# A change to a kernel

A Trainium2 kernel in raw Bass. Each change is traced through the code before it is run; then its result is given, and at the end why.

## The kernel

This version passes the check below. Parts that the changes do not touch are left out, as marked.

~~~python
import concourse.bass as bass
from concourse import mybir
from contextlib import ExitStack
fp32 = mybir.dt.float32
bf16 = mybir.dt.bfloat16
i32 = mybir.dt.int32
u8 = mybir.dt.uint8
ALU = mybir.AluOpType
ACT = mybir.ActivationFunctionType
AX = mybir.AxisListType
DVE_ENGINE = [mybir.EngineType.DVE]
PE_ENGINE = [mybir.EngineType.PE]
P = 128
D = 128
# ... lines 15 to 23 left out
NTP = NT + 1
NP = NTP * P
LAST = N - (NT - 1) * P
EJ = -(-E // P)
ELAST = E - (P - 1) * EJ
SU = 16
EJP = -(-EJ // SU) * SU
NCH = -(-(EJ + NT) // 16) * 16
CQ = 4
NQ = NCH // CQ
RING = 4
SLOTS = P * NCH
# ... lines 36 to 39 left out
def sweep(eng, stages, tiles=None, count=NQ, straight=False):
# ... lines 41 to 55 left out
    if straight:
# ... lines 57 to 63 left out
def gnn_resnorm_kernel(nc, x_in, src_in, dst_in, type_in, rfeat, relw, loopw,
# ... lines 65 to 67 left out
    with ctx:
        def sb(name, shape, dt, where=ctx):
            return where.enter_context(nc.sbuf_tensor(name, shape, dt))
        def sem(name, where=None):
            if where is None:
                return ctx.enter_context(nc.semaphore(name))
            where.sems.append(nc.alloc_semaphore(name))
            return where.sems[-1]
        class Phase(ExitStack):
            def __init__(self):
                super().__init__()
                self.sems = []
            def __exit__(self, *exc):
                if self.sems and exc[0] is None:
                    nc.clear_and_free_semaphores(self.sems)
                    nc.all_engine_barrier()
                return super().__exit__(*exc)
        s_tick = sem("waits_taken")
        ps = ctx.enter_context(nc.psum_tensor("ps", [P, 8, 512], fp32))
# ... lines 87 to 89 left out
        k1_tab = nc.dram_tensor("k1_tab", [P, NCH, HEADS * F1 + HEADS], fp32, kind="Internal").ap()
        x3_tab = nc.dram_tensor("x3_tab", [NP, D], fp32, kind="Internal").ap()
        zo_tab = nc.dram_tensor("zo_tab", [P, NCH, ZW], fp32, kind="Internal").ap()
        hb_tab = nc.dram_tensor("hb_tab", [P, NCH, 2 * P], u8, kind="Internal").ap()
        rec_tab = nc.dram_tensor("rec_tab", [SLOTS + P * EJP, 4], i32, kind="Internal").ap()
        dl_tab = nc.dram_tensor("dl_tab", [NCH, P], bf16, kind="Internal").ap()
        x_sb = sb("x_sb", [P, NTP, D], fp32)
        ident = sb("ident", [P, P], fp32)
        ident_b = sb("ident_b", [P, P], bf16)
        lane = sb("lane", [P, P], fp32)
        part = sb("part", [P, 1], fp32)
        src_row = sb("src_row", [P, NCH], i32)
        chunk_tile = sb("chunk_tile", [1, NCH], i32)
        pair_tile = sb("pair_tile", [1, NPAIR], i32)
        pair_at = sb("pair_at", [1, NPAIR], i32)
        pair_ok = sb("pair_ok", [P, NPAIR, 2], fp32)
        early = ctx.enter_context(ExitStack())
        y_row = sb("y_row", [P, NCH], i32, early)
        dl_f = sb("dl_f", [P, NCH], fp32, early)
        with Phase() as ph:
# ... lines 110 to 118 left out
            row_i = sb("row_i", [P, EJP], i32, ph)
            pay = sb("pay", [P, EJP, 4], i32, ph)
# ... lines 121 to 126 left out
            src_e = sb("src_e", [P, EJP], i32, ph)
            dst_e = sb("dst_e", [P, EJP], i32, ph)
            typ_e = sb("typ_e", [P, EJP], i32, ph)
# ... lines 130 to 133 left out
            tmp_i = sb("tmp_i", [P, EJP], i32, ph)
# ... lines 135 to 141 left out
            nch_i = sb("nch_i", [P, NT], i32, ph)
            ends = sb("ends", [P, NT], fp32, ph)
            end_col = sb("end_col", [NT, 1], fp32, ph)
            chunk_no = sb("chunk_no", [NT, NCH], fp32, ph)
            past = sb("past", [NT, NCH], fp32, ph)
            npr_f = sb("npr_f", [P, NT], fp32, ph)
            npr_i = sb("npr_i", [P, NT], i32, ph)
# ... lines 149 to 186 left out
            s_y = sem("y_products", ph)
# ... lines 188 to 199 left out
            with nc.Block() as block:
                @block.sync
                def _(sp):
# ... lines 203 to 213 left out
                    for c in range(2):
                        sp.dma_start(rec_tab[0:SLOTS, :].rearrange("(p c) w -> p c w", p=P)
                                     [:, c * (NCH // 2):(c + 1) * (NCH // 2), :],
                                     pay[:, 0:NCH // 2, :]).then_inc(s_blank, 16)
# ... lines 218 to 235 left out
                def _(pool):
                    nc.gpsimd.iota(lane[:], pattern=[[1, P]], base=0, channel_multiplier=0,
# ... lines 238 to 242 left out
                    nc.gpsimd.iota(chunk_no[:], pattern=[[1, NCH]], base=0, channel_multiplier=0,
                                   allow_small_or_imprecise_dtypes=True).then_inc(s_iota, 1)
                    pool.wait_ge(s_blank, 32)
                    for j in range(EJ):
# ... lines 247 to 250 left out
                        nc.gpsimd.indirect_dma_start(
                            out=rec_tab, out_offset=bass.IndirectOffsetOnAxis(ap=row_i[:, j:j + 1], axis=0),
# ... lines 253 to 255 left out
                def _(dve):
# ... lines 257 to 266 left out
                    v.memset(pay[:, 0:NCH // 2, 1:2], NT * P).then_inc(s_blank_made, 1)
                    v.memset(pay[:, 0:NCH // 2, 2:3], -1).then_inc(s_blank_made, 1)
# ... lines 269 to 280 left out
                    link(v.tensor_scalar(tri[:], lane[:], part[:, 0:1], None, ALU.is_gt))
                    v.nop().then_inc(s_id, 1)
                    link(v.tensor_scalar(ident[:], lane[:], part[:, 0:1], None, ALU.is_equal))
                    v.nop().then_inc(s_id, 1)
                    link(v.tensor_copy(ident_b[:], ident[:]))
# ... lines 286 to 314 left out
                    def rows(a, b):
# ... lines 316 to 321 left out
                        link(v.scalar_tensor_tensor(out=rank[:, w], in0=tmp_f[:, w], scalar=float(NCH),
                                                    in1=rank[:, w], op0=ALU.mult, op1=ALU.add))
                        link(v.tensor_scalar(tmp_f[:, w], tile_b[:, w], float(NT), None, ALU.is_ge))
                        link(v.scalar_tensor_tensor(out=tmp_f[:, w], in0=own_row[:, w], scalar=float(SLOTS),
# ... lines 326 to 347 left out
                    rows(0, CUT)
# ... lines 349 to 358 left out
                    rows(CUT, EJP)
# ... lines 360 to 363 left out
                    for c in range(2):
                        h = slice(c * NCH // 2, (c + 1) * NCH // 2)
                        dve.wait_ge(s_tile, c + 1)
                        link(v.tensor_copy(chunk_tile[0:1, h], ps[0:1, 4 + c, 0:NCH // 2]))
# ... lines 368 to 386 left out
                    link(v.tensor_scalar(pair_at[:], pair_tmp[:], float(NCH - 2), None, ALU.min))
# ... lines 388 to 391 left out
                    for m in range(GROUPS):
                        dve.wait_ge(s_y, m + 1)
# ... lines 394 to 400 left out
                def _(act):
                    for t in range(NA):
                        act.wait_ge(s_hot, t + 1)
                        if t:
                            act.wait_ge(s_cnt_a, t)
                        nc.scalar.activation(junk[:], eq[:, t, :], ACT.Copy, accum_out=cnt[:, t:t + 1])\
                          .then_inc(s_cnt_a, 1)
                    for m in range(XG):
                        a, b = 4 * m, min(4 * m + 4, NTP)
                        act.wait_ge(s_xtp, m + 1)
                        nc.scalar.activation(x_t[:, a * P:b * P], ps[:, 6 + m % 2, 0:(b - a) * P], ACT.Copy)\
                          .then_inc(s_xt, 1)
                @block.tensor
                def _(pe):
# ... lines 415 to 422 left out
                    for m in range(XG):
# ... lines 424 to 426 left out
                        for t in range(a, b):
                            last = nc.tensor.transpose(ps[:, 6 + m % 2, (t - a) * P:(t - a + 1) * P],
                                                       x_sb[:, t, :], ident[:])
# ... lines 430 to 435 left out
                    for c in range(2):
                        nc.tensor.matmul(ps[0:1, 4 + c, 0:NCH // 2], onesf[0:NT, 0:1],
                                         past[:, c * NCH // 2:(c + 1) * NCH // 2], start=True, stop=True)\
# ... lines 439 to 444 left out
                    nc.tensor.matmul(ps[0:1, 7, 0:NPAIR], onesf[0:NT, 0:1], pair_past[:, 0:NPAIR],
                                     start=True, stop=True)
                    nc.tensor.matmul(ps[:, 0, 0:NPAIR + 1], odd_rows[:], pair_past[:], start=True, stop=True)\
                      .then_inc(s_pt, 1)
                    pe.wait_ge(s_free, 1)
                    pe.wait_ge(s_w, 48)
                    for m in range(GROUPS):
                        if m >= 2:
                            pe.wait_ge(s_yc, m - 1)
                        for k in range(UN):
                            t, g = divmod(UN * m + k, GRP)
# ... lines 456 to 498 stand in the diff
                    pool.wait_ge(s_free, q - (RING - 1))
                for c in range(CQ):
                    nc.gpsimd.indirect_dma_start(
                        out=ring[:, s, c, 0:width], out_offset=None, in_=table,
                        in_offset=bass.IndirectOffsetOnAxis(ap=rows[:, q * CQ + c:q * CQ + c + 1], axis=0))\
                      .then_inc(s_gath[s], 16)
            return gather
        def gathered(q, s):
            if isinstance(q, int):
                return (q // RING + 1) * 16 * CQ
# ... lines 509 to 540 left out
        lane_ps = ps[:, 7, 0:P]
# ... lines 542 to 545 left out
        def hot_quad(q, out_ap, op=ALU.is_equal):
            return nc.vector.tensor_tensor(
                out_ap, lane_ps.unsqueeze(1).broadcast_to([P, CQ, P]),
                dl_f[:, bass.ds(q * CQ, CQ)].unsqueeze(2).broadcast_to([P, CQ, P]), op)
# ... lines 550 to 584 left out
        acc = sb("acc", [P, NTP, HEADS * F1 + HEADS], fp32, acc0)
        with Phase() as ph:
            W = D + 1
            ring = sb("ring_0", [P, RING, CQ, W], fp32, ph)
            hots = sb("hots_0", [P, RING, CQ, P], fp32, ph)
            dl_b = sb("dl_b_0", [P, RING, CQ * P], bf16, ph)
            bytes_0 = sb("hot_bytes_0", [P, RING, CQ, 2 * P], u8, ph)
            s_byt = sem("hot_bytes_made_0", ph)
            s_bst = [sem(f"hot_bytes_stored_0_{s}", ph) for s in range(RING)]
            s_ini = sem("acc_cleared_0", ph)
            s_gath = [sem(f"gathered_0_{s}", ph) for s in range(RING)]
            s_hot = sem("hot_0", ph)
# ... lines 597 to 607 stand in the diff
                        sp.dma_start(dl_b[:, s, :], dl_tab.rearrange("(q c) e -> q (c e)", c=CQ)[bass.ds(q, 1), :]
                                     .broadcast_to([P, CQ * P])).then_inc(s_dl[s], 16)
                    def keep_bytes(q, s):
                        sp.wait_ge(s_byt, q * 2 + 2)
                        sp.dma_start(zo_tab[:, bass.ds(q * CQ, CQ), D:ZW], bytes_0[:, s].bitcast(fp32))\
                          .then_inc(s_bst[s], 16)
                        sp.dma_start(hb_tab[:, bass.ds(q * CQ, CQ), :], bytes_0[:, s]).then_inc(s_bst[s], 16)
                    sweep(sp, [(2, targets), (0, keep_bytes)], straight=True)
                    for s in range(RING):
# ... lines 617 to 630 stand in the diff
                            dve.wait_ge(s_sum, q - (RING - 1))
                        hot_quad(q, hots[:, s]).then_inc(s_hot, 1)
                    def hot_bytes(q, s):
                        dve.wait_ge(s_dl[s], loaded(q, s))
                        if not isinstance(q, int) or q >= RING:
                            dve.wait_ge(s_bst[s], 2 * (loaded(q, s) - 16))
                        nc.vector.tensor_scalar(bytes_0[:, s, :, 0:P],
                                                dl_b[:, s, :].rearrange("p (c e) -> p c e", e=P),
                                                part[:, 0:1], None, ALU.is_equal).then_inc(s_byt, 1)
                        hot_quad(q, bytes_0[:, s, :, P:2 * P]).then_inc(s_byt, 1)
                    tiles = TilesAhead(DVE_ENGINE)
                    def add(q, s):
                        dve.wait_ge(s_sum, q + 1)
                        if not isinstance(q, int) or q >= 1:
                            dve.wait_ge(s_acc, q * CQ)
                        for c in range(CQ):
                            a = acc[:, bass.ds(tiles[q, c], 1), 0:W].rearrange("p t w -> p (t w)")
                            ins = nc.vector.tensor_tensor(a, sum_of(s, c), a, ALU.add)
                            ins.then_inc(s_acc, 1)
                            if c < CQ - 1:
                                dve.wait_ge(s_acc, q * CQ + (c + 1))
                    sweep(dve, [(1, hot), (0, add), (0, hot_bytes),
# ... lines 653 to 658 stand in the diff
                        if not isinstance(q, int) or q >= 2:
                            pe.wait_ge(s_acc, (q - 1) * CQ)
                        for c in range(CQ):
                            last = nc.tensor.matmul(sum_of(s, c), hots[:, s, c, :], ring[:, s, c, :],
                                                    start=True, stop=True)
                        last.then_inc(s_sum, 1)
                    sweep(pe, [(0, total)], straight=True)
        def split_bf16(link, exact, parts, rest):
            v = nc.vector
            link(v.tensor_copy(parts(0), exact))
            link(v.tensor_tensor(rest, exact, parts(0), ALU.subtract))
# ... lines 670 to 676 left out
        def dense_layer(name, ph, first, k, f, fc_in, fc_b, h_b, w_in, s_in, d_in, skip_in, skip_b,
# ... lines 678 to 681 left out
            RS = 3
            turn_a, made_a, turn_b = ((0, 1), (2, 3), (4, 5)) if first else ((0, 1, 2, 3), (4, 5), (6, 7))
            made_b = (6, 7, 0, 1, 2, 3) if first else (0, 1, 2, 3, 4, 5)
            feats = acc[:, :, 0:k * D]
# ... lines 686 to 691 left out
            rows = sb(f"rows_{name}", [P, RS, 4, hf + 2 * HEADS], fp32, ph)
# ... lines 693 to 715 left out
            s_c = sem(f"products_added_{name}", ph)
# ... lines 717 to 730 left out
            with nc.Block() as block:
                @block.sync
                def _(sp):
# ... lines 734 to 745 left out
                    for g, (a, b) in enumerate(FOURS):
                        sp.wait_ge(s_rows, b)
                        sp.dma_start(tab[:, a:b, 0:hf + HEADS], rows[:, g % RS, 0:b - a, 0:hf + HEADS])\
# ... lines 749 to 757 left out
                def _(dve):
                    v = nc.vector
                    link = linker(dve, s_l)
                    if first:
                        v.tensor_scalar(den[:, :, 0], acc[:, :, D], 1.0, None, ALU.max).then_inc(s_deg, 1)
                        dve.wait_ge(s_fc, 16)
                        v.tensor_tensor(fc[:, 0, :], fc[:, 0, :], ident[:], ALU.add).then_inc(s_wr, 1)
                        dve.wait_ge(s_rt, 1)
                        link(v.reciprocal(den[:], den[:]))
                    else:
                        link(v.reciprocal(den[:], acc[:, :, k * D:k * D + HEADS]))
                    for a, b in PIECES:
                        if first:
                            v.tensor_tensor(feats[:, a:b, :], acc[:, a:b, 0:D],
                                            den[:, a:b, :].broadcast_to([P, b - a, D]), ALU.mult).then_inc(s_h, 1)
                        else:
                            v.tensor_tensor(feats[:, a:b, :].rearrange("p t (h f) -> p t h f", h=HEADS),
                                            acc[:, a:b, 0:k * D].rearrange("p t (h f) -> p t h f", h=HEADS),
# ... lines 776 to 784 left out
                    def add(g):
# ... lines 786 to 788 left out
                        if first:
                            v.scalar_tensor_tensor(out=x_sb[:, a:b, :], in0=made, scalar=0.0, in1=x_sb[:, a:b, :],
                                                   op0=ALU.max, op1=ALU.add).then_inc(s_c, 1)
                        else:
                            v.tensor_tensor(x_sb[:, a:b, :], made, x_sb[:, a:b, :], ALU.add).then_inc(s_c, 1)
                    def centre(p):
                        a, b = PIECES[p]
                        dve.wait_ge(s_c, NG if p == 2 else 4 * p + 4)
# ... lines 797 to 814 left out
                    def read(g):
# ... lines 816 to 820 left out
                        for t in range(a, b):
# ... lines 822 to 825 left out
                            if t == NT and not first:
                                v.memset(rows[:, r, t - a, hf:hf + HEADS], -BIG)
                                v.tensor_copy(rows[:, r, t - a, hf + HEADS:], made[:, hf + HEADS:hf + 2 * HEADS])
                                v.tensor_copy(rows[:, r, t - a, 0:hf], made[:, 0:hf]).then_inc(s_rows, 1)
                            else:
                                v.tensor_copy(rows[:, r, t - a, :], made[:, 0:hf + 2 * HEADS]).then_inc(s_rows, 1)
# ... lines 832 to 856 left out
                def _(pool):
                    for g, (a, b) in enumerate(FOURS):
                        pool.wait_ge(s_rows, b)
                        if first:
                            nc.gpsimd.tensor_copy(a_src[:, a:b, :], rows[:, g % RS, 0:b - a, hf:hf + HEADS])
                        nc.gpsimd.tensor_copy(a_dst[:, a:b, :], rows[:, g % RS, 0:b - a, hf + HEADS:])\
                          .then_inc(s_as, 1)
# ... lines 864 to 915 left out
                def _(pe):
                    def turn(g):
# ... lines 918 to 921 left out
                        for n in range(k):
                            for t in range(a, b):
                                last = nc.tensor.transpose(ps[:, turn_a[g % 2 * k + n], (t - a) * P:(t - a + 1) * P],
                                                           feats[:, t, n * P:(n + 1) * P], ident[:])
                        last.then_inc(s_ta, 1)
                    def product(g):
                        a, b = FOURS[g]
                        pe.wait_ge(s_sa, k * (g + 1))
                        if g >= 2:
                            pe.wait_ge(s_c, g - 1)
# ... lines 932 to 937 left out
                    def x_turn(g):
# ... lines 939 to 942 left out
                        for t in range(a, b):
                            last = nc.tensor.transpose(ps[:, turn_b[g % 2], (t - a) * P:(t - a + 1) * P],
                                                       x_sb[:, t, :], ident[:])
# ... lines 946 to 965 left out
                    pe.wait_ge(s_c, NG)
# ... lines 967 to 970 left out
        def source_maximum(name, f, t_tab, keep_tab, most):
            W = HEADS * f + HEADS
            RW = W + SPLIT_W
            HP = 3 * HEADS
            with Phase() as ph:
                ring = sb(f"ring_{name}", [P, RING, CQ, RW], fp32, ph)
# ... lines 977 to 986 left out
                s_ini = sem(f"constants_{name}", ph)
# ... lines 988 to 999 left out
                with nc.Block() as block:
                    @block.sync
                    def _(sp):
                        def keep(q, s):
                            sp.wait_ge(s_gath[s], gathered(q, s))
                            sp.dma_start(keep_tab[:, bass.ds(q * CQ, CQ), :],
                                         ring[:, s, :, 0:W]).then_inc(s_keep[s], 16)
                        sweep(sp, [(0, keep)], straight=True)
                        for s in range(RING):
                            sp.wait_ge(s_keep[s], NQ // RING * 16)
                    @block.gpsimd
                    def _(pool):
                        nc.gpsimd.iota(place_no[:], pattern=[[HP, CQ], [1, HEADS]], base=0, channel_multiplier=0,
                                       allow_small_or_imprecise_dtypes=True).then_inc(s_no, 1)
                        def gather(q, s):
                            if q >= RING:
                                pool.wait_ge(s_pack, q - (RING - 1))
                                pool.wait_ge(s_keep[s], loaded(q, s) - 16)
                                pool.sem_inc(s_tick, 1)
                            for c in range(CQ):
                                nc.gpsimd.indirect_dma_start(
                                    out=ring[:, s, c, :], out_offset=None, in_=t_tab,
                                    in_offset=bass.IndirectOffsetOnAxis(
                                        ap=src_row[:, q * CQ + c:q * CQ + c + 1], axis=0))\
                                  .then_inc(s_gath[s], 16)
                        sweep(pool, [(0, gather)], straight=True)
                    @block.vector
                    def _(dve):
# ... lines 1028 to 1030 left out
                        link(v.tensor_copy(lane_ps, lane[:]))
# ... lines 1032 to 1037 left out
                        v.tensor_copy(pick[:], pick_1[:].unsqueeze(2).broadcast_to([CQ * HP, CQ * HEADS, P]))\
                         .then_inc(s_ini, 1)
                        v.tensor_scalar(far[:], ident[:].unsqueeze(1).broadcast_to([P, HEADS, P]), -BIG, None,
                                        ALU.mult).then_inc(s_ini, 1)
# ... lines 1042 to 1060 left out
                        sweep(dve, [(0, reduce(0)), (0, reduce(1)), (0, top(0)), (0, reduce(2)), (0, top(1)),
                                    (0, reduce(3)), (0, top(2)), (2, other), (0, tiles.ahead),
                                    (0, top(3))], straight=True)
                    @block.scalar
                    def _(act):
                        def pack(q, s):
                            act.wait_ge(s_gath[s], gathered(q, s))
                            if not isinstance(q, int) or q >= RING:
                                act.wait_ge(s_turn, q - (RING - 1))
                            nc.scalar.activation(parts[:, s, :].rearrange("p (c w) -> p c w", w=HP),
                                                 ring[:, s].bitcast(bf16)[:, :, 2 * W:2 * RW], ACT.Copy)\
                              .then_inc(s_pack, 1)
                        def line(q, s):
                            act.wait_ge(s_turn, q + 1)
                            if not isinstance(q, int) or q >= RING:
                                act.wait_ge(s_spread, (q - RING) * CQ + CQ)
                            nc.scalar.activation(lines[:, s, :], turned(s), ACT.Copy).then_inc(s_line, 1)
                        sweep(act, [(2, pack), (1, line)], straight=True)
                    @block.tensor
                    def _(pe):
                        pe.wait_ge(s_ini, 2)
# ... lines 1082 to 1100 left out
                        sweep(pe, [(1, turn), (0, spread)], straight=True)
        def target_rows(name, ph, a_src, a_dst, most, exp_n, own):
# ... lines 1103 to 1107 left out
            with nc.Block() as block:
                @block.vector
                def _(dve):
                    v = nc.vector
                    link = linker(dve, s_l)
                    link(v.tensor_copy(both[:, :, 0:HEADS], a_dst[:]))
                    link(v.tensor_tensor(most[:], most[:], a_src[:], ALU.max))
                    link(v.tensor_tensor(own[:], a_src[:], a_dst[:], ALU.add))
                    link(v.scalar_tensor_tensor(out=own[:], in0=own[:], scalar=0.2, in1=own[:],
                                                op0=ALU.mult, op1=ALU.max))
                    link(v.tensor_tensor(most[:], most[:], a_dst[:], ALU.add))
                    m = both[:, :, HEADS:2 * HEADS]
                    link(v.scalar_tensor_tensor(out=m, in0=most[:], scalar=0.2, in1=most[:],
                                                op0=ALU.mult, op1=ALU.max))
                    v.tensor_tensor(own[:], own[:], m, ALU.subtract).then_inc(s_m, 1)
                    split_bf16(link, both[:], lambda k: exp_n[:, :, k, :], rest[:])
                @block.scalar
                def _(act):
                    act.wait_ge(s_m, 1)
                    nc.scalar.activation(own[:], own[:], ACT.Exp).then_inc(s_g, 1)
        def attend_pairs(name, f, t_tab, keep_tab, exp_n, own):
            hf = HEADS * f
            W = hf + HEADS
            HW = 3 * 2 * HEADS
            OP = 4
            NO = NPAIR // OP
            OC = 2 * OP
            ZR, HR, WR, MS = 4, 8, 2, 3
            HB_AHEAD = 2
            with Phase() as ph:
                ring = sb(f"ring_{name}", [P, ZR, OP, 2, W], fp32, ph)
                hb = sb(f"hot_bytes_{name}", [P, HR, OP, 2, 2 * P], u8, ph)
                msg = sb(f"msg_{name}", [P, MS, OC, W], fp32, ph)
# ... lines 1141 to 1144 left out
                s_ini = sem(f"acc_begun_{name}", ph)
# ... lines 1146 to 1162 left out
                def rows_of(g):
                    return ring[:, g % ZR].rearrange("p a c w -> p (a c) w")
# ... lines 1165 to 1173 left out
                with nc.Block() as block:
                    @block.sync
                    def _(sp):
# ... lines 1177 to 1182 left out
                        def rows_in(g):
                            if g >= ZR:
                                sp.wait_ge(s_msg, g - ZR + 1)
                            for a in range(OP):
                                sp.dma_start(ring[:, g % ZR, a], keep_tab[:, bass.ds(places[g // 4][g % 4 * OP + a], 2), :])\
                                  .then_inc(s_row[g % ZR], 16)
                        places = {}
                        for g in range(-HB_AHEAD, NO):
                            if g + HB_AHEAD < NO:
                                if (g + HB_AHEAD) % 4 == 0:
                                    b = (g + HB_AHEAD) // 4
                                    places.pop(b - 2, None)
                                    places[b] = registers([mybir.EngineType.SP], pair_at, b * 4, NCH - 2)
                                bytes_in(g + HB_AHEAD)
                            if g == 2:
                                sp.dma_start(acc[:, :, 0:W], t_tab[:, 0:W].rearrange("(t p) w -> p t w", p=P))\
# ... lines 1199 to 1202 left out
                    def _(pool):
                        for g in range(NO):
                            pool.wait_ge(s_e, g + 1)
                            if g >= MS:
                                pool.wait_ge(s_sum, (g - MS + 1) * OP)
                            nc.gpsimd.tensor_tensor(
                                msg[:, g % MS, :, 0:hf].rearrange("p c (h f) -> p c h f", f=f),
                                rows_of(g)[:, :, 0:hf].rearrange("p c (h f) -> p c h f", f=f),
                                msg[:, g % MS, :, hf:W].unsqueeze(3).broadcast_to([P, OC, HEADS, f]), ALU.mult)\
                              .then_inc(s_msg, 1)
                    @block.vector
                    def _(dve):
                        v = nc.vector
                        v.tensor_scalar(most_ok[:], pair_ok[:].rearrange("p a c -> p (a c)"), -1.0, BIG,
                                        ALU.add, ALU.mult).then_inc(s_ini, 1)
                        dve.wait_ge(s_ini, 1)
# ... lines 1219 to 1225 left out
                        def score_sum(g):
                            dve.wait_ge(s_row[g % ZR], loaded_pairs(g, ZR))
                            dve.wait_ge(s_s, 6 * g + 1)
                            v.tensor_tensor(score_of(g), sent_part(g, 0), rows_of(g)[:, :, hf:W], ALU.add)\
# ... lines 1230 to 1244 left out
                        def begin():
                            dve.wait_ge(s_own, 16)
                            a = acc[:, :, 0:hf].rearrange("p t (h f) -> p t h f", f=f)
                            v.tensor_tensor(a, a, own[:].unsqueeze(3).broadcast_to([P, NTP, HEADS, f]), ALU.mult)\
                             .then_inc(s_ini, 1)
                            v.tensor_copy(acc[:, :, hf:W], own[:]).then_inc(s_ini, 1)
                            dve.wait_ge(s_ini, 3)
                        def add(g, a):
# ... lines 1253 to 1255 left out
                            t = acc[:, bass.ds(tiles[g % 4 * OP + a], 1), 0:W].rearrange("p t w -> p (t w)")
                            v.tensor_tensor(t, ps[:, a, 0:W], t, ALU.add).then_inc(s_acc, 1)
# ... lines 1258 to 1285 left out
                    def _(act):
# ... lines 1287 to 1291 left out
                        def exponential(g):
# ... lines 1293 to 1295 left out
                            nc.scalar.activation(msg[:, g % MS, :, hf:W], score_of(g), ACT.Exp).then_inc(s_e, 1)
# ... lines 1297 to 1308 left out
                    def _(pe):
# ... lines 1310 to 1319 left out
                        def total(g):
                            pe.wait_ge(s_msg, g + 1)
                            pe.wait_ge(s_hot, g + 1)
                            for a in range(OP):
                                if g >= 1:
                                    pe.wait_ge(s_acc, (g - 1) * OP + a + 1)
                                for c in range(2):
                                    last = nc.tensor.matmul(ps[:, a, 0:W], hots[:, g % WR, 2 * a + c, :],
# ... lines 1328 to 1338 left out
        def attend_batches(name, f, t_tab, a_dst, last_neg, top_neg):
            hf = HEADS * f
            W = hf + HEADS
            HW = 3 * HEADS
            BC = 16
            NB = NCH // BC
            ZR, HR, WR, NR = 3, 3, 2, 4
            GROUPS = ((0, 3), (3, 6), (6, 9), (9, 12), (12, 14), (14, 16))
            NG = len(GROUPS)
            with Phase() as ph:
                ring = sb(f"ring_{name}", [P, ZR, BC, W], fp32, ph)
                msg = sb(f"msg_{name}", [P, WR, BC, W], fp32, ph)
# ... lines 1351 to 1363 left out
                s_ini = sem(f"targets_split_{name}", ph)
# ... lines 1365 to 1382 left out
                def sums(c):
                    bank, at = (c // 3, c % 3) if c < 12 else (4 + (c - 12) // 2, c % 2)
                    return ps[:, bank, at * W:(at + 1) * W]
# ... lines 1386 to 1397 left out
                with nc.Block() as block:
                    @block.sync
                    def _(sp):
                        for b in range(NB):
                            if b >= HR:
                                sp.wait_ge(s_hot, b - HR + 1)
                            sp.dma_start(hb[:, b % HR], hb_tab[:, b * BC:(b + 1) * BC, :]).then_inc(s_hb[b % HR], 16)
                    @block.gpsimd
                    def _(pool):
                        for b in range(NB):
                            if b >= ZR:
                                pool.wait_ge(s_m, 2 * (b - ZR + 1))
                            for c in range(BC):
                                nc.gpsimd.indirect_dma_start(
                                    out=ring[:, b % ZR, c, :], out_offset=None, in_=t_tab,
                                    in_offset=bass.IndirectOffsetOnAxis(
                                        ap=src_row[:, b * BC + c:b * BC + c + 1], axis=0))\
                                  .then_inc(s_gath[b % ZR], 16)
                    @block.vector
                    def _(dve):
                        v = nc.vector
                        link = linker(dve, s_l)
                        link(v.memset(acc[:, :, 0:D + HEADS], 0.0))
# ... lines 1421 to 1425 left out
                        v.nop().then_inc(s_ini, 1)
                        def scores(b):
# ... lines 1428 to 1433 left out
                            v.tensor_tensor(sent, sent, ring[:, b % ZR, :, hf:W], ALU.add).then_inc(s_sc, 1)
# ... lines 1435 to 1450 left out
                        def messages(b):
                            dve.wait_ge(s_f, b + 1)
                            for c0 in range(0, BC, BC // 2):
                                c = slice(c0, c0 + BC // 2)
                                v.tensor_tensor(
                                    msg[:, b % WR, c, 0:hf].rearrange("p c (h f) -> p c h f", f=f),
                                    ring[:, b % ZR, c, 0:hf].rearrange("p c (h f) -> p c h f", f=f),
# ... lines 1458 to 1461 left out
                        def add(b, n):
                            dve.wait_ge(s_sum, NG * b + n + 1)
                            s = b % NR
                            for c in range(*GROUPS[n]):
                                at = b * BC + c
                                tile = tiles[at // CQ, at % CQ]
                                a = acc[:, bass.ds(tile, 1), 0:W].rearrange("p t w -> p (t w)")
# ... lines 1469 to 1492 left out
                        dve.wait_ge(s_acc, NCH)
                        dve.wait_ge(s_last, NCH)
# ... lines 1495 to 1497 left out
                    def _(act):
# ... lines 1499 to 1503 left out
                        def shift(b):
# ... lines 1505 to 1514 left out
                            nc.scalar.activation(msg[:, b % WR, :, hf:W], low[:, b % WR], ACT.Exp,
# ... lines 1516 to 1528 left out
                    def _(pe):
                        tiles = TilesAhead(PE_ENGINE)
                        pe.wait_ge(s_ini, 1)
# ... lines 1532 to 1543 left out
                        def lanes(b):
                            pe.wait_ge(s_lt, b + 1)
                            nc.tensor.transpose(lane_row(b), lane_top[:, b % NR, :], ident[:]).then_inc(s_row, 1)
# ... lines 1547 to 1550 left out
                        def totals(b):
                            pe.wait_ge(s_hot, b + 1)
                            for n, (c0, c1) in enumerate(GROUPS):
# ... lines 1554 to 1574 left out
        with Phase() as l1:
# ... lines 1576 to 1580 left out
            with Phase() as ph:
# ... lines 1582 to 1584 left out
            with Phase() as ph:
                target_rows("n1", ph, a_src, a_dst, most, exp_n, own)
            attend_pairs("e1", F1, t1_tab, k1_tab, exp_n, own)
        def normalize_block(name):
            with Phase() as ph:
                ln_dve, ln_act = normalizer(name, ph)
                s_l = sem(f"arithmetic_{name}", ph)
                with nc.Block() as block:
                    @block.vector
                    def _(dve):
                        ln_dve(dve, linker(dve, s_l))
                    @block.scalar
                    def _(act):
                        ln_act(act)
        with Phase() as l2:
# ... lines 1600 to 1603 left out
            with Phase() as ph:
# ... lines 1605 to 1607 left out
            with Phase() as ph:
# ... lines 1609 to 1614 left out
                with nc.Block() as block:
                    @block.vector
                    def _(dve):
# ... lines 1618 to 1621 left out
                        link(v.tensor_tensor(den[:], acc[:, :, D:D + HEADS], rf, ALU.mult))
# ... lines 1623 to 1625 left out
                        a = acc[:, :, 0:D]
# ... lines 1627 to 1637 left out
                    def _(act):
                        nc.scalar.activation(last_neg[:], last_neg[:], ACT.Exp, bias=top_neg[:, 0:1], scale=-1.0)\
                          .then_inc(s_rf, 1)
                        act.wait_ge(s_low, 1)
                        nc.scalar.activation(low[:], low[:], ACT.Exp).then_inc(s_ex, 1)
# ... lines 1643 to 1645 left out
        with Phase() as l3:
# ... lines 1647 to 1662 left out
            with Phase() as ph:
                s_l = sem("arithmetic_u0", ph)
                s_f = sem("square_sums_u0", ph)
                s_t = sem("squares_and_roots_u0", ph)
                s_u = sem("unit_ready", ph)
                s_o = sem("unit_stored", ph)
                with nc.Block() as block:
                    @block.vector
                    def _(dve):
                        v = nc.vector
                        link = linker(dve, s_l)
                        capsule_norm(dve, link, x_sb, unit, s_f, s_t, 0)
                        v.nop().then_inc(s_u, 1)
                    @block.scalar
                    def _(act):
                        nc.scalar.activation(u[:], x_sb[:], ACT.Square).then_inc(s_t, 1)
                        act.wait_ge(s_f, 1)
                        nc.scalar.activation(nrm[:], nrm[:], ACT.Sqrt).then_inc(s_t, 1)
                    @block.sync
                    def _(sp):
                        sp.wait_ge(s_u, 1)
                        sp.dma_start(x3_tab.rearrange("(t p) d -> p t d", p=P), unit[:]).then_inc(s_o, 16)
                        sp.wait_ge(s_o, 16)
            def first_round(name):
                OC = 8
                NO = NCH // OC
                ZR, WR = 5, 2
                with Phase() as ph:
# ... lines 1691 to 1717 left out
                    s_t = sem(f"squares_and_roots_{name}", ph)
# ... lines 1719 to 1723 left out
                    with nc.Block() as block:
                        @block.sync
                        def _(sp):
                            def bytes_in(g):
                                if g >= ZR:
                                    sp.wait_ge(s_hot, g - ZR + 1)
                                sp.dma_start(hb[:, g % ZR], hb_tab[:, g * OC:(g + 1) * OC, :]).then_inc(s_hb[g % ZR], 16)
                            def keep(g):
                                sp.wait_ge(s_z[g % ZR], rows_gathered(g))
                                sp.dma_start(zo_tab[:, g * OC:(g + 1) * OC, 0:D], z[:, g % ZR]).then_inc(s_zst[g % ZR], 16)
                            for g in range(-3, NO):
                                if g + 3 < NO:
                                    bytes_in(g + 3)
                                if g >= 0:
                                    keep(g)
                            for s in range(ZR):
                                sp.wait_ge(s_zst[s], NO // ZR * 16)
                        @block.gpsimd
                        def _(pool):
                            for g in range(NO):
                                if g >= ZR:
                                    pool.wait_ge(s_msg, g - ZR + 1)
                                    pool.wait_ge(s_zst[g % ZR], use(g) - 16)
                                    pool.sem_inc(s_tick, 1)
                                for c in range(OC):
                                    nc.gpsimd.indirect_dma_start(
                                        out=z[:, g % ZR, c, :], out_offset=None, in_=x3_tab,
                                        in_offset=bass.IndirectOffsetOnAxis(
                                            ap=src_row[:, g * OC + c:g * OC + c + 1], axis=0))\
                                      .then_inc(s_z[g % ZR], 16)
                        @block.vector
                        def _(dve):
# ... lines 1756 to 1803 left out
                            for k in range(-1, NO + 1):
# ... lines 1805 to 1830 left out
                                if late and k % 2 == 0 and k // 2 * 16 < NCH:
                                    tiles.load(k // 2)
                            dve.wait_ge(s_acc, NCH)
                            v.nop().then_inc(s_f, 1)
                            capsule_norm(dve, linker(dve, s_l), u_sum, u, s_f, s_t, 0)
                            v.nop().then_inc(s_go, 1)
                        @block.scalar
                        def _(act):
# ... lines 1839 to 1862 left out
                            nc.scalar.activation(u[:], u_sum[:], ACT.Square).then_inc(s_t, 1)
                            act.wait_ge(s_f, 2)
                            nc.scalar.activation(nrm[:], nrm[:], ACT.Sqrt).then_inc(s_t, 1)
                        @block.tensor
                        def _(pe):
# ... lines 1868 to 1889 left out
                            for k in range(-2, NO):
                                if k + 2 < NO:
                                    expand(k + 2)
                                    if k % 2 and (k + 3) * OC < NCH:
# ... lines 1894 to 1896 left out
            def later_rounds(name, rounds):
                OP = 4
                NO = NPAIR // OP
                OC = 2 * OP
                ZR, WR = 6, 2
                parts = [(0, 13), (13, 26), (26, 38), (38, NTP)]
                with Phase() as ph:
# ... lines 1904 to 1955 left out
                    with nc.Block() as block:
                        @block.sync
                        def _(sp):
                            for g in range(rounds * NO):
                                o = g % NO
                                if o % 4 == 0:
                                    places = registers([mybir.EngineType.SP], pair_at, o, NCH - 2)
                                if g >= ZR:
                                    sp.wait_ge(s_msg, g - ZR + 1)
                                    sp.wait_ge(s_hot, g - ZR + 1)
                                for a in range(OP):
                                    sp.dma_start(zo[:, g % ZR, a],
                                                 zo_tab[:, bass.ds(places[o % 4 * OP + a], 2), :])\
                                      .then_inc(s_z[g % ZR], 16)
# ... lines 1970 to 1991 left out
                        def _(dve):
# ... lines 1993 to 2038 left out
                            for r in range(rounds):
# ... lines 2040 to 2068 left out
                                for n, (a, b) in enumerate(parts):
                                    dve.wait_ge(s_sq, 4 * r + n + 1)
                                    v.tensor_reduce(norms(a, b), capsules(u, a, b), AX.X, ALU.add).then_inc(s_ss, 1)
                                for n, (a, b) in enumerate([(parts[0][0], parts[1][1]), (parts[2][0], parts[3][1])]):
# ... lines 2073 to 2080 left out
                        def _(act):
# ... lines 2082 to 2102 left out
                            for r in range(rounds):
# ... lines 2104 to 2117 left out
                                for n, (a, b) in enumerate([(parts[0][0], parts[1][1]), (parts[2][0], parts[3][1])]):
# ... lines 2119 to 2155 left out
            with Phase() as ph:
# ... lines 2157 to 2159 left out
                s_o = sem("result_stored", ph)
                with nc.Block() as block:
                    @block.vector
                    def _(dve):
                        link = linker(dve, s_l)
                        link(nc.vector.tensor_tensor(x_sb[:], x_sb[:], u[:], ALU.add))
                        ln_dve(dve, link)
                        nc.vector.nop().then_inc(s_x, 1)
                    @block.scalar
                    def _(act):
                        ln_act(act)
                    @block.sync
                    def _(sp):
                        sp.wait_ge(s_x, 1)
                        sp.dma_start(out[0:(NT - 1) * P, :].rearrange("(t p) d -> p t d", p=P),
                                     x_sb[:, 0:NT - 1, :]).then_inc(s_o, 16)
                        sp.dma_start(out[(NT - 1) * P:N, :], x_sb[0:LAST, NT - 1, :]).then_inc(s_o, 16)
                        sp.wait_ge(s_o, 32)
# ... lines 2178 to 2195 left out
~~~

## The check

Each version is built for the chip and then run in the instruction-level simulator with its race detector on. The run must end, and the outputs must be finite and agree with the reference within bounds. A version can fail by a data race, a semaphore race, a deadlock, NaN or inf, wrong values, a read of memory that it has not written, or a refusal by the build. The simulator fills memory that was never written with NaN and refuses most reads of bytes that still belong to an earlier tile.

## Change 1, to the kernel above

~~~diff
--- before.py
+++ after.py
@@ -456,43 +456,6 @@
                             last = nc.tensor.matmul(ps[:, m % 2 * UN + k, :], x_t[:, t * P:(t + 1) * P],
                                                     w0[:, 4 * g:4 * g + 4, :], start=True, stop=True)
                         last.then_inc(s_y, 1)
-        with Phase() as ph:
-            rec = sb("rec", [P, NCH, 4], i32, ph)
-            dl_t = sb("dl_t", [P, -(-NCH // P), P], bf16, ph)
-            s_r = sem("records_in", ph)
-            s_c = sem("records_unpacked", ph)
-            s_t = sem("dl_transposed", ph)
-            s_d = sem("dl_rows_ready", ph)
-            s_o = sem("dl_rows_stored", ph)
-            BL = -(-NCH // P)
-            with nc.Block() as block:
-                @block.sync
-                def _(sp):
-                    sp.dma_start(rec[:], rec_tab[0:SLOTS, :].rearrange("(p c) w -> p c w", p=P)).then_inc(s_r, 16)
-                    sp.wait_ge(s_d, BL)
-                    for b in range(BL):
-                        rows = min(P, NCH - b * P)
-                        sp.dma_start(dl_tab[b * P:b * P + rows, :], dl_t[0:rows, b, :]).then_inc(s_o, 16)
-                    sp.wait_ge(s_o, 16 * BL)
-                @block.vector
-                def _(dve):
-                    v = nc.vector
-                    dve.wait_ge(s_r, 16)
-                    v.tensor_copy(dl_f[:], rec[:, :, 2]).then_inc(s_c, 1)
-                    v.tensor_copy(y_row[:], rec[:, :, 0]).then_inc(s_c, 1)
-                    v.tensor_copy(src_row[:], rec[:, :, 1]).then_inc(s_c, 1)
-                    for b in range(BL):
-                        rows = min(P, NCH - b * P)
-                        dve.wait_ge(s_t, b + 1)
-                        v.tensor_copy(dl_t[0:rows, b, :], ps[0:rows, b, 0:P]).then_inc(s_d, 1)
-                    dve.wait_ge(s_c, 3)
-                @block.tensor
-                def _(pe):
-                    pe.wait_ge(s_c, 1)
-                    for b in range(BL):
-                        rows = min(P, NCH - b * P)
-                        nc.tensor.transpose(ps[0:rows, b, 0:P], dl_f[:, b * P:b * P + rows], ident[:])\
-                          .then_inc(s_t, 1)
         def gather_quads(pool, table, rows, ring, s_gath, s_free, width):
             def gather(q, s):
                 if q >= RING:
@@ -597,11 +560,31 @@
             s_sum = sem("summed_0", ph)
             s_acc = sem("added_0", ph)
             s_dl = [sem(f"targets_0_{s}", ph) for s in range(RING)]
+            rec = sb("rec", [P, NCH, 4], i32, ph)
+            dl_t = sb("dl_t", [P, -(-NCH // P), P], bf16, ph)
+            s_r = [sem(f"records_in_{n}", ph) for n in range(2)]
+            s_y = sem("gather_rows_known", ph)
+            s_c = sem("targets_and_sources_unpacked", ph)
+            s_t = sem("dl_transposed", ph)
+            s_d = sem("dl_rows_ready", ph)
+            s_o = sem("dl_rows_stored", ph)
+            BL = -(-NCH // P)
+            rec_cut = [(0, P), (P, NCH)]
+            def turned_dl(b):
+                return ps[0:min(P, NCH - b * P), 4 + b // 4, b % 4 * P:(b % 4 + 1) * P]
             def sum_of(s, c):
                 return ps[:, 2 * (s % 2) + c // 3, c % 3 * W:(c % 3 + 1) * W]
             with nc.Block() as block:
                 @block.sync
                 def _(sp):
+                    for n, (a, b) in enumerate(rec_cut):
+                        sp.dma_start(rec[:, a:b, :], rec_tab[0:SLOTS, :].rearrange("(p c) w -> p c w", p=P)[:, a:b, :])\
+                          .then_inc(s_r[n], 16)
+                    for b in range(BL):
+                        rows = min(P, NCH - b * P)
+                        sp.wait_ge(s_d, b + 1)
+                        sp.dma_start(dl_tab[b * P:b * P + rows, :], dl_t[0:rows, b, :]).then_inc(s_o, 16)
+                    sp.wait_ge(s_o, 16 * BL)
                     def targets(q, s):
                         if not isinstance(q, int) or q >= RING:
                             sp.wait_ge(s_byt, (q - RING) * 2 + 1)
@@ -617,14 +600,32 @@
                         sp.wait_ge(s_bst[s], NQ // RING * 32)
                 @block.gpsimd
                 def _(pool):
-                    pool.wait_ge(s_ini, 2)
+                    pool.wait_ge(s_y, 1)
                     gather = gather_quads(pool, y_tab, y_row, ring, s_gath, s_sum, D)
-                    sweep(pool, [(0, gather)], straight=True)
+                    def gather_known(q, s):
+                        if q == rec_cut[1][0] // CQ:
+                            pool.wait_ge(s_y, 2)
+                        gather(q, s)
+                    sweep(pool, [(0, gather_known)], straight=True)
                 @block.vector
                 def _(dve):
-                    nc.vector.memset(acc[:], 0.0).then_inc(s_ini, 1)
-                    nc.vector.memset(ring[:], 1.0).then_inc(s_ini, 1)
-                    nc.vector.tensor_copy(lane_ps, lane[:]).then_inc(s_ini, 1)
+                    v = nc.vector
+                    def unpack_rows(n):
+                        a, b = rec_cut[n]
+                        dve.wait_ge(s_r[n], 16)
+                        v.tensor_copy(y_row[:, a:b], rec[:, a:b, 0]).then_inc(s_y, 1)
+                    v.memset(ring[:, :, :, D:W], 1.0).then_inc(s_ini, 1)
+                    v.tensor_copy(lane_ps, lane[:]).then_inc(s_ini, 1)
+                    unpack_rows(0)
+                    v.memset(acc[:], 0.0).then_inc(s_ini, 1)
+                    unpack_rows(1)
+                    v.tensor_copy(dl_f[:], rec[:, :, 2]).then_inc(s_c, 1)
+                    v.tensor_copy(src_row[:], rec[:, :, 1]).then_inc(s_c, 1)
+                    for b in range(BL):
+                        rows = min(P, NCH - b * P)
+                        dve.wait_ge(s_t, min(b // 4 * 4 + 4, BL))
+                        v.tensor_copy(dl_t[0:rows, b, :], turned_dl(b)).then_inc(s_d, 1)
+                    dve.wait_ge(s_c, 2)
                     dve.wait_ge(s_ini, 3)
                     def hot(q, s):
                         if not isinstance(q, int) or q >= RING:
@@ -653,6 +654,10 @@
                                 (0, tiles.ahead)], straight=True)
                 @block.tensor
                 def _(pe):
+                    pe.wait_ge(s_c, 1)
+                    for b in range(BL):
+                        nc.tensor.transpose(turned_dl(b), dl_f[:, b * P:min((b + 1) * P, NCH)], ident[:]).then_inc(s_t, 1)
+                    pe.wait_ge(s_ini, 2)
                     def total(q, s):
                         pe.wait_ge(s_hot, q + 1)
                         pe.wait_ge(s_gath[s], gathered(q, s))
~~~

### Trace

1. The hunks in order.
- Hunk 1 removes the record-unpacking Phase: `rec`, `dl_t`, `s_r`, `s_c`, `s_t`, `s_d`, `s_o`, transposes into `ps[0:rows, b, 0:P]`, and its closing barrier.
- Hunk 2 re-declares these in the gather phase, with `s_r` split in two, a new `s_y`, `rec_cut = [(0, P), (P, NCH)]` and `turned_dl(b)` in bank `4 + b // 4`. SP gains two `rec` loads and the `dl_tab` stores.
- Hunk 3 replaces Pool's `wait_ge(s_ini, 2)` by `s_y` waits. VectorE narrows the `ring` memset to `D:W`, reorders the `s_ini` increments, and unpacks `y_row`, `dl_f`, `src_row`, `dl_t`.
- Hunk 4 adds the transposes and `pe.wait_ge(s_ini, 2)` to TensorE.

2. Constants. The final `parts` list ends `(38, NTP)`, which suggests NT near 50; E, NCH and BL are defined through lines left out. The trace is run for general BL. `rec_cut[1]` needs NCH > 128. The passing code reads `ps[0:1, 4 + c, 0:NCH // 2]`, one bank of 512, so NCH ≤ 1024 and BL ≤ 8. Banks used by `turned_dl` are therefore 4 (b = 0..3) and 5 (b = 4..7).

3. Waits lost with the removed block. The closing barrier ordered `y_row`, `dl_f`, `src_row` and `dl_tab` before the gather phase. Each needs a new edge, taken below. `rec_tab` is written in the first Phase, whose exit barrier still stands before the new `rec` loads, as it stood before the old one.

4. `rec` loads. `s_r[0]` and `s_r[1]` each count one DMA, so 16 means that part landed. `unpack_rows(0)` waits `s_r[0]`, `unpack_rows(1)` waits `s_r[1]`. The copies of `rec[:, :, 2]` and `rec[:, :, 1]` follow both waits on VectorE. No shared count can be filled by the wrong DMA.

5. `y_row` against the gathers. `s_y` reaches 1 after columns 0:128 and 2 after 128:NCH. Quad q reads columns 4q..4q+3. q = 0 reads 0..3, q = 31 reads 124..127, both under `wait_ge(s_y, 1)`. q = 32 equals `128 // CQ` and waits for 2 before reading column 128. `gather` already tests `if q >= RING` as plain Python under `straight=True`, so q is an int and the comparison works. Could `s_y >= 1` be met by the second copy alone? Both increments sit on VectorE instructions, whose queue the Trainium skill's page "PSUM — Partial Sum Buffer" gives as strict FIFO, and the `acc` memset and the `s_r[1]` wait lie between them. Closed.

6. `ring` memset against the gathers. Pool no longer waits on `s_ini`. The gather writes `ring[:, s, c, 0:width]` with width D = 128; the memset now writes only column 128. The bytes are disjoint. Columns 0:128 are no longer pre-filled: is any read before a write? `total` waits `s_gath[s]` for `gathered(q, s)` = 64 on the first turn, four gathers over all 128 partitions, with no bounds option in the printed call. Every read column is written first.

7. `ring` column 128 against TensorE. Increments of `s_ini` in order: ring memset 1, `lane_ps` copy 2, `acc` memset 3. `pe.wait_ge(s_ini, 2)` is met after the second VectorE increment, covering the memset. A second path exists: `dve.wait_ge(s_ini, 3)` precedes `hot`, and `total` waits `s_hot`. All increments come from one engine, and the total of 3 matches the kept wait.

8. `acc` and `lane_ps`. `add` and `hot_quad` run after `dve.wait_ge(s_ini, 3)`, so the same-engine read-after-write on both carries a semaphore.

9. `dl_f`. The copy raises `s_c` to 1; `src_row` raises it to 2. TensorE waits 1 before the transposes. Could the `src_row` increment, the next instruction on the queue, meet that wait first? It is the same FIFO queue, same element count, writing another tensor; the first increment belongs to `dl_f`. VectorE's own read in `hot_quad` follows `dve.wait_ge(s_c, 2)`. `src_row` is next read in later phases, behind this phase's barrier, and the wait of 2 confirms completion.

10. PSUM banks. The same page states that two engines on one bank and quadrant at once collide even at disjoint columns. Transposes b = 0..3 write bank 4 at columns 0, 128, 256, 384. VectorE's wait is `min(b // 4 * 4 + 4, BL)`: for b = 0..3 it is min(4, BL), so all writes to bank 4 are complete before the first read. With BL = 4 or less, that is all transposes. With BL = 6, b = 4 and 5 write bank 5 while VectorE reads bank 4, a different bank; reading b = 4 waits min(8, 6) = 6. The page "TensorE: Matmul & The Clock Gate" states that matmuls end in program order, so `s_t` counts name the transposes uniquely. The `lane_ps` copy writes bank 7, never reached. `sum_of(s, c)` uses banks `2 * (s % 2) + c // 3`, 0 to 3. No overlap with 4 or 5.

11. Packing four transposes in a bank. Each clears written-bits over the bank but not data, and nothing accumulates there, so earlier blocks stay readable. The last block has `rows = NCH - b*P` partitions; the input slice `b * P:min((b + 1) * P, NCH)` has the same count, and the copy reads only `0:rows`. Operands are fp32 into fp32 PSUM; the copy writes bf16 to SBUF, which is legal.

12. `dl_tab`. Store b waits `s_d >= b + 1`, raised by copy b. `sp.wait_ge(s_o, 16 * BL)` is the full total of all stores, and it precedes the `sweep` with `targets`, which reads `dl_tab`. No intermediate value of `s_o` is waited on.

13. Deadlock. SP loads need nothing; VectorE waits `s_r`; TensorE waits `s_c` 1, raised before VectorE's `s_t` wait; SP waits `s_d`, then `s_o`. Pool runs q = 0..3, then waits `s_sum`, which needs `s_hot`, raised after the prologue ends. The prologue depends on nothing from Pool. No cycle.

14. Space and names. `rec` adds 16·NCH bytes a partition, at most 16 KiB, `dl_t` at most 2 KiB. Printed residents: `acc` size depends on HEADS and F1, left out; `ring` 8,256 B, `hots` 8,192 B, `dl_b` 4,096 B, `bytes_0` 4,096 B. The total cannot be formed; later phases hold larger rings beside `acc`. Six more semaphores join about 17 of the 256 on the core, of which some are reserved. The names `rec`, `dl_t` and the semaphore names are used once, since the old block is gone.

15. Weighing. Every edge of the removed barrier has a replacement. The riskiest new access is VectorE's read of `turned_dl(b)` from a bank shared with sibling transposes, closed by `dve.wait_ge(s_t, min(b // 4 * 4 + 4, BL))`; next is the gather beside the memset, closed by the slice `D:W`. The forecast is a pass, with space the remaining unknown.

Verdict before the run: it passes the check (chance of passing: 85 in 100).

### Result

The version passed the check.

## Why change 1 passed

A near version failed with a data race:

~~~text
PsumBankConflict: PSUM bank conflict (core 0): DVE READ(ps) and the earlier PE WRITE(ps) both use PSUM bank 4, partitions 0-31, and nothing orders them: the earlier instruction is PE instruction #563 and engine DVE is only synchronized with PE instructions through #560.
Prior Instruction I-19177 :  PE Matmult out=[dt.float32@ps_set+2432:[[4096, 128], [1, 128]]] in=[dt.float32@ident_set:[[128, 128], [1, 128]], dt.float32@dl_f_set+384:[[880, 128], [1, 128]]] start_tensor_calc=True stop_tensor_calc=True is_transpose=True tile_size=(128, 128) tile_position=(0, 0)  update:S[dl_transposed]++1
[cut]
~~~

From that version to this one:

~~~diff
--- before.py
+++ after.py
@@ -624,5 +624,5 @@
                     for b in range(BL):
                         rows = min(P, NCH - b * P)
-                        dve.wait_ge(s_t, b + 1)
+                        dve.wait_ge(s_t, min(b // 4 * 4 + 4, BL))
                         v.tensor_copy(dl_t[0:rows, b, :], turned_dl(b)).then_inc(s_d, 1)
                     dve.wait_ge(s_c, 2)
~~~

The change packs the transposes of `dl_f` four to a PSUM bank: `turned_dl(b)` lies in bank `4 + b // 4` at columns `b % 4 * P`. The Trainium skill's page "PSUM — Partial Sum Buffer" states that two engines on one bank and quadrant at once collide, even at disjoint columns. TensorE waits for no read between these transposes, so a block may be read only when the sibling transposes into its bank are done.

The line that secures this is `dve.wait_ge(s_t, min(b // 4 * 4 + 4, BL))`. The message prints a row step of 880 for `dl_f`, so NCH = 880 and BL = 7. Blocks 0 to 3 wait for 4 and blocks 4 to 6 wait for 7.

The near version waited `b + 1`. Its message names a transpose reading `dl_f_set+384` and writing `ps_set+2432`, which is 4·512 + 384: block 3 in bank 4, PE instruction #563. VectorE was synchronized only through #560, three earlier, so the read is likely the copy of block 0 after `s_t >= 1`. Message and skill page agree on the rule.

The original kernel also waited `b + 1`, safely, because `ps[0:rows, b, 0:P]` gave each block its own bank. How the passing version behaves on the chip is not run.

The trace in hindsight. Step 10 decided it, and step 15 named the right line. One count is false: step 14 adds six semaphores, but the diff declares seven, since `s_r` is a list of two beside `s_y`, `s_c`, `s_t`, `s_d` and `s_o`; the total stays below the 256 on the core, of which some are reserved, and the version passed, so nothing turns on it.

Steps 2 and 10 ran without NCH; the message gives 880, so BL = 7, banks 4 and 5, and a last block of 112 rows. That is inside step 2's bound of 8. Step 14 rested on left-out sizes; the pass settles space, with `rec` at 14,080 B a partition. Step 6 rested on all offsets in `y_row` being valid, which left-out lines set. Steps 5, 7 and 9 took increment order from queue order; the simulator accepted it, which settles nothing about the chip.

To carry over. When a change packs several TensorE outputs into one PSUM bank and TensorE writes them without waiting for the reads, check that another engine's read of any of them waits for the count of the last write into that bank and quadrant, not only for the write of its own columns.
